# A change to a kernel

A Trainium2 kernel in Tile. Each change is traced through the code before it is run; then its result is given, and at the end why.

## The inputs

From the reference program:

~~~python
kernel_name = 'mk_adj_preln_d2_adj_256_fd6e89'
def setup_inputs(seed: int = 0):
    np.random.seed(seed)
    _w = jnp.asarray
    def _rec_inputs():
        import jax
        import jax.numpy as jnp
        _gk = jax.random.key(seed)
        x = -0.0002928 + 1 * jax.random.normal(jax.random.fold_in(_gk, 1), (16, 1024, 256), jnp.float32)
        _a = jax.random.bernoulli(jax.random.fold_in(_gk, 2), 0.0078125, (1024, 1024))
        _a = jnp.logical_or(_a, jnp.swapaxes(_a, -1, -2))
        _a = jnp.logical_or(_a, jnp.eye(1024, dtype=bool))
        _af = _a.astype(jnp.float32)
        _af = _af * jax.random.uniform(jax.random.fold_in(_gk, 3), (1024, 1024), jnp.float32, 0.05, 5.06092)
        adj = _af
        return x, adj
    x, adj = _rec_inputs()
    def _L0_gnn_setup():
        import jax, jax.numpy as jnp
        import numpy as np
        HEADS = 4
        key = jax.random.key(seed)
        k1, k2, k3 = jax.random.split(key, 3)
        B, N, C = (16, 1024, 256)
        x = jax.random.normal(k1, (B, N, C), dtype=jnp.float32)
        para = jnp.ones((1, C, 32, 32), dtype=jnp.float32)
        adj = jax.random.normal(k2, (N, N), dtype=jnp.float32)
        kv_w = jax.random.normal(k3, (C, 2 * C), dtype=jnp.float32) * 0.02
        return {'x': x, 'para': para, 'adj': adj, 'kv_w': kv_w}
    _L0_gnn_all = _L0_gnn_setup()
    _L0_gnn_in = {k: v for k, v in _L0_gnn_all.items() if k in ('para', 'kv_w', )}
    del _L0_gnn_all
    def _L1_gnn_setup():
        import jax, jax.numpy as jnp
        import numpy as np
        EPS = 1e-05
        def _batchnorm(x, gamma, beta):
            mu = jnp.mean(x, axis=0)
            var = jnp.var(x, axis=0)
            return (x - mu) * jax.lax.rsqrt(var + EPS) * gamma + beta
        key = jax.random.key(seed)
        ks = jax.random.split(key, 4)
        b, n, d, h, o = (32, 2048, 256, 512, 256)
        features = jax.random.normal(ks[0], (b, n, d), dtype=jnp.float32)
        A = jax.random.uniform(ks[1], (n, n), dtype=jnp.float32)
        lim1 = float(np.sqrt(6.0 / (d + h)))
        W1 = jax.random.uniform(ks[2], (h, d), minval=-lim1, maxval=lim1, dtype=jnp.float32)
        b1 = jnp.zeros((h,), jnp.float32)
        lim2 = float(np.sqrt(6.0 / (h + o)))
        W2 = jax.random.uniform(ks[3], (o, h), minval=-lim2, maxval=lim2, dtype=jnp.float32)
        b2 = jnp.zeros((o,), jnp.float32)
        g1 = jnp.ones((h,), jnp.float32)
        be1 = jnp.zeros((h,), jnp.float32)
        g2 = jnp.ones((o,), jnp.float32)
        be2 = jnp.zeros((o,), jnp.float32)
        return {'features': features, 'A': A, 'W1': W1, 'b1': b1, 'g1': g1, 'be1': be1, 'W2': W2, 'b2': b2, 'g2': g2, 'be2': be2}
    _L1_gnn_all = _L1_gnn_setup()
    _L1_gnn_in = {k: v for k, v in _L1_gnn_all.items() if k in ('W1', 'b1', 'g1', 'be1', 'W2', 'b2', 'g2', 'be2', )}
    del _L1_gnn_all
    return {
        "x": x,
        "adj": adj,
        "L0_gnn_para": _L0_gnn_in["para"],
        "L0_gnn_kv_w": _L0_gnn_in["kv_w"],
        "L1_gnn_W1": _L1_gnn_in["W1"],
        "L1_gnn_b1": _L1_gnn_in["b1"],
        "L1_gnn_g1": _L1_gnn_in["g1"],
        "L1_gnn_be1": _L1_gnn_in["be1"],
        "L1_gnn_W2": _L1_gnn_in["W2"],
        "L1_gnn_b2": _L1_gnn_in["b2"],
        "L1_gnn_g2": _L1_gnn_in["g2"],
        "L1_gnn_be2": _L1_gnn_in["be2"],
    }
~~~

## The kernel

This version passes the check below. Parts that the changes do not touch are left out, as marked.

~~~python
import math
from contextlib import ExitStack
import concourse.bass as bass
import concourse.tile as tile
from concourse import mybir
from concourse.bass import ts
from concourse.masks import make_identity
from concourse._compat import with_exitstack
F32 = mybir.dt.float32
AF = mybir.ActivationFunctionType
ALU = mybir.AluOpType
AX = mybir.AxisListType
PSUM = bass.MemoryType.PSUM
DRAM = bass.MemoryType.DRAM
P = 128
# ... lines 16 to 39 left out
):
    nc = tc.nc
    B, N, C = x.shape
    HD = C // HEADS
    F1 = W1.shape[0]
    NC = N // P
    CC = C // P
    FC = F1 // P
    NH = N // 512
    TT = B * N // 512
    SCALE = (1.0 + 1e-06) / (math.sqrt(HD) + 1e-06)
    const = ctx.enter_context(tc.tile_pool(name="fconst", bufs=1))
    dram = ctx.enter_context(tc.tile_pool(name="fdram", bufs=1, space=DRAM))
# ... lines 53 to 59 stand in the diff
    z1_d = [dram.tile([P, FC, 512], F32, tag=f"fz1_{t}", name=f"fz1_{t}") for t in range(TT)]
    ident = const.tile([P, P], F32, tag="ident", name="f_ident")
    make_identity(nc, ident)
# ... lines 63 to 72 left out
    lasting = ctx.enter_context(tc.tile_pool(name="flasting", bufs=1))
# ... lines 74 to 79 left out
    class BatchNorm:
        def __init__(self, st, n, gamma, beta, name, offset=None):
            self.st, self.gamma, self.beta, self.offset = st, gamma, beta, offset
            self.mv = const.tile([P, n, 2], F32, tag=f"{name}_mv", name=f"f_{name}_mv")
            one = lambda k: const.tile([P, n], F32, tag=f"{name}_{k}", name=f"f_{name}_{k}")
            self.var, self.rstd, self.ms = one("var"), one("rstd"), one("ms")
            self.s, self.t = one("s"), one("t")
        def invert(self, f0, f1, triples=None):
            for f in range(f0, f1):
                nc.vector.bn_aggr(
                    self.mv[:, f, :],
                    self.st[:, f, :, :].rearrange("p t s -> p (t s)")
                    if triples is None
                    else triples,
                )
            at = slice(f0, f1)
            nc.vector.tensor_scalar_add(self.var[:, at], self.mv[:, at, 1], EPS)
            nc.gpsimd.tensor_tensor(
                self.rstd[:, at], self.var[:, at], mhalf[:, : f1 - f0], ALU.pow
            )
            if self.offset is not None:
                mean = self.mv[:, at, 0]
                nc.vector.tensor_add(mean, mean, self.offset[:, at])
                nc.vector.tensor_sub(mean, self.offset[:, at], mean)
        def affine(self, f0, f1):
            at = slice(f0, f1)
            nc.vector.tensor_mul(self.s[:, at], self.rstd[:, at], self.gamma[:, at])
            if self.offset is not None:
                for f in range(f0, f1):
                    one = slice(f, f + 1)
# ... lines 110 to 122 left out
    def relu_on(z, f2):
        for i in range(2):
            f = f2 + i
            nc.scalar.activation(
# ... lines 127 to 129 left out
                bias=bn1.t[:, f : f + 1],
                scale=bn1.s[:, f : f + 1],
# ... lines 132 to 142 left out
    with ExitStack() as stage:
        ps_s = stage.enter_context(tc.tile_pool(name="fps_s", bufs=3, space=PSUM))
        big = stage.enter_context(tc.tile_pool(name="fbig", bufs=1))
        two = stage.enter_context(tc.tile_pool(name="ftwo", bufs=2))
        w4 = stage.enter_context(tc.tile_pool(name="fw4", bufs=5))
        pp = stage.enter_context(tc.tile_pool(name="fpp", bufs=NC))
        ow = stage.enter_context(tc.tile_pool(name="fow", bufs=1))
        small = stage.enter_context(tc.tile_pool(name="fsmall", bufs=2))
        st1 = big.tile([P, FC, TT, 6], F32, tag="st1", name="f_st1")
        bn1.st = st1
        def load_x(b, step=NC):
# ... lines 154 to 159 left out
        adj_t = []
# ... lines 161 to 172 left out
        class Norm:
# ... lines 174 to 204 left out
            def stats(self, c0, c1):
                for c in range(c0, c1):
                    nc.vector.bn_stats(self.st[:, c, :], self.xt[:, c, :])
                for c in range(c0, c1):
                    nc.vector.bn_aggr(self.mv[:, c, :], self.st[:, c, :])
            def invert(self, c0=0, c1=NC):
                at = slice(c0, c1)
                nc.vector.tensor_scalar_add(self.var[:, at], self.mv[:, at, 1], EPS)
                nc.gpsimd.tensor_tensor(
                    self.rstd[:, at], self.var[:, at], mhalf[:, : c1 - c0], ALU.pow
                )
# ... lines 216 to 225 left out
            def relu(self, c0, c1, shifts=True):
# ... lines 227 to 230 left out
                for c in range(c0, c1):
                    nc.scalar.activation(
# ... lines 233 to 235 left out
                        bias=self.shift[:, c : c + 1],
                        scale=self.rstd[:, c : c + 1],
                        accum_out=None if self.sums is None else self.sums[:, c : c + 1],
                    )
        norms, hs, sums_of, cols, rows, ws = {}, {}, {}, {}, {}, {}
        def prepare_start(b):
            sums_of[b] = small.tile([P, NC], F32, tag="sums", name=f"f_sums_{b}")
# ... lines 243 to 248 left out
        def prepare_row(b):
# ... lines 250 to 271 left out
            w = w4.tile([P, N], F32, tag="w4", name="f_w_0_0")
            for g in range(NH):
                at = slice(512 * g, 512 * (g + 1))
                nc.scalar.activation(
                    w[:, at], first[:, at], AF.Abs, bias=cols[0][:, 0:1], scale=0.5 / C
# ... lines 277 to 279 left out
            for g in range(NH):
                at = slice(512 * g, 512 * (g + 1))
                nc.vector.scalar_tensor_tensor(
                    w[:, at], w[:, at], 1.0, adj_t[0][:, at], ALU.subtract, ALU.mult
                )
            ws[0, 0] = w
        def weights(b, c):
            differences(b, c)
            masked(b, c)
        def differences(b, c, w=None):
            if w is None:
                w = w4.tile([P, N], F32, tag="w4", name=f"f_w_{b}_{c}")
            nc.scalar.activation(
                w, rows[b], AF.Abs, bias=cols[b][:, c : c + 1], scale=0.5 / C
# ... lines 294 to 299 stand in the diff
        hTs = {}
        def turn_h(b, queue=nc.gpsimd):
            hTs[b] = []
            for d in range(CC):
                t = pp.tile([P, 4, NC, 32], F32, tag="acc", name=f"f_hQ_{b}_{d}", bufs=2)
                nc.vector.transpose(
                    t.rearrange("p k c r -> p c k r"),
                    hs[b][:, :, ts(d, P)].rearrange("p c (k i) -> p c k i", k=4),
                )
                to = pp.tile([P, N], F32, tag="p", name=f"f_hT_{b}_{d}")
                for a in range(4):
                    for k in range(4):
                        queue.dma_start(
                            to[ts(k, 32), ts(a, 32 * NC)],
                            t[ts(a, 32), k].rearrange("i c r -> i (c r)"),
                        )
                hTs[b].append(to)
        def graph(b, between):
            gps = [ps_s.tile([P, N], F32, tag="s", name=f"f_gps_{b}_{d}") for d in range(CC)]
            hT = None
            para_t = []
            for c in range(NC):
                for step in between.get(c, ()):
                    step()
                if c == 5:
                    for d in range(CC):
                        t = w4.tile([P, N], F32, tag="w4", name=f"f_para_{b}_{d}")
# ... lines 327 to 344 left out
            kT = big.tile([P, CC, N], F32, tag="kT", name=f"f_kT_{b}")
            qT = big.tile([P, CC, N], F32, tag="qT", name=f"f_qT_{b}")
# ... lines 347 to 352 left out
            for d in range(CC):
# ... lines 354 to 363 left out
                nc.scalar.copy(kT[:, d, :], ps)
                queries(d)
            for step in values(b, hT, v):
                step()
            return qT, kT, v
        def values(b, hT, v):
            copies = []
            for c4 in range(0, NC, 4):
# ... lines 372 to 380 left out
                        )
                copies.append(
# ... lines 383 to 392 stand in the diff
        def pair_sums(b, n0, n1):
            n = n1 - n0
            a = h_pairs(b, n0, n1)
            t = pp.tile([P, 4, 2, P], F32, tag="p", name=f"f_gs_{b}_{n0}")
            s1, s2, s3, s4 = (t[:, q, :n] for q in range(4))
            nc.vector.tensor_sub(s3, a(0, 0), a(1, 0))
            nc.vector.tensor_add(s1, a(1, 0), a(1, 1))
            nc.vector.tensor_sub(s2, s1, a(0, 0))
            nc.vector.tensor_sub(s4, a(0, 1), s2)
            nc.gpsimd.dma_start(
                gs_d[b][:, 4 * n0 : 4 * n1].rearrange("p (s n) q -> p s n q", s=4), t[:, :, :n]
            )
        def turn_h_aside(b):
            for d in range(CC):
                t = pp.tile([P, 4, NC, 32], F32, tag="p", name=f"f_hQ_{b}_{d}")
                nc.vector.transpose(
                    t.rearrange("p k c r -> p c k r"),
                    hs[b][:, :, ts(d, P)].rearrange("p c (k i) -> p c k i", k=4),
                )
                to = hT_d[b][d].rearrange("(k i) n -> i k n", k=4)
                for a in range(4):
                    nc.gpsimd.dma_start(
                        to[:, :, ts(a, 32 * NC)],
                        t[ts(a, 32)].rearrange("i k c r -> i k (c r)"),
# ... lines 417 to 441 stand in the diff
                nc.sync.dma_start(t, hT_d[b][d])
# ... lines 443 to 461 stand in the diff
            def make_t1(n):
                t1[n] = part_w(n, 0, 1)
                nc.vector.tensor_sub(t1[n], t1[n], part_w(n, 0, 0))
            def make_t2(n):
                nc.vector.tensor_sub(t2[n], part_w(n, 1, 1), t1[n])
            def make_t4(n):
                t4[n] = part_w(n, 1, 0)
                nc.vector.tensor_sub(t4[n], t4[n], t2[n])
            x = ps_t.tile([P, 512], F32, tag="t", name=f"f_gpsx_{b}")
            m7 = ps_o.tile([P, 512], F32, tag="o", name=f"f_gps7_{b}")
            c_of = {(d, g): gps[d][:, ts(g, 512)] for d in range(CC) for g in range(NH)}
            def one(ps, left, right, n, more=True, fresh=False):
                nc.tensor.matmul(
                    ps,
                    left,
                    right,
                    start=fresh and n == 0,
                    stop=(n == PAIRS - 1),
                    skip_group_check=more,
                )
# ... lines 482 to 559 stand in the diff
            kt1 = part(0, 1)
            nc.vector.tensor_sub(kt1, kt1, part(0, 0))
            nc.vector.tensor_sub(kt4, part(1, 0), kt2)
# ... lines 563 to 571 stand in the diff
            class Seven:
                def __init__(self, name, n, c, turned):
# ... lines 574 to 582 left out
                def product(self, m):
                    w = lambda i, k: kvw_t[:, k, ts(2 * self.n + i, P)]
                    s = lambda q: sums[:, self.n, q]
                    left, right = {
# ... lines 587 to 589 left out
                        4: (w(1, 1), kt4),
                        5: (s(0), kt1),
                        6: (s(1), kt2),
                        7: (s(2), kt3),
                    }[m]
                    ps, more = self.ps["x" if m in (1, 3, 5, 6) else m], m in (3, 5, 6)
                    if not self.turned:
                        nc.tensor.matmul(
                            ps, left, right, start=not more, stop=True, skip_group_check=more
                        )
                        return
                    for n in range(4):
                        nc.tensor.matmul(
                            ps[:, n],
                            right[:, ts(n, P)],
                            left,
                            start=not more and n == 0,
# ... lines 607 to 611 left out
                def add(self, i, j, m):
# ... lines 613 to 618 left out
            V.add(0, 0, 2)
# ... lines 620 to 622 left out
            for d in range(CC):
                nc.vector.tensor_mul(qT[:, d, :], both(d), qT[:, d, :])
            V.product(7)
            V.product(5)
            V.copy(1, 1)
# ... lines 628 to 633 stand in the diff
            norm.invert(4, NC)
            V.product(4)
            V.product(3)
            V.copy(0, 1)
            V.add(1, 0, 4)
            K = Seven("k", 0, lambda i, j: kT[:, i, ts(j, 512)], False)
# ... lines 640 to 643 left out
            K.add(0, 0, 2)
# ... lines 645 to 650 left out
            if last:
                for step in todo:
                    step()
# ... lines 654 to 660 left out
            def late():
                K.add(1, 0, 7)
                K.add(1, 1, 7)
                K.add(1, 0, 4)
            if last:
                late()
# ... lines 667 to 676 stand in the diff
                    for e in range(2):
                        rows_e = slice(e * HD, (e + 1) * HD)
                        nc.tensor.matmul(
                            ps[:, e, :],
                            kT[rows_e, pair, ts(m, P)],
                            qT[rows_e, pair, ts(g, 512)],
# ... lines 683 to 685 left out
                    p = pp.tile([P, 2, 512], F32, tag="p", name=f"f_p_{b}_{s}_{m}")
                    nc.scalar.activation(p, ps, AF.Exp)
                    p_of[s, m] = p
                    if m == 1:
                        acc = pp.tile(
                            [P, 2, 512], F32, tag="acc", name=f"f_acc_{b}_{s}", bufs=2
                        )
                        nc.vector.tensor_add(acc, p_of[s, 0], p)
                        acc_of[s] = acc
                    elif m == 3:
                        odd = ow.tile([P, 2, 16, 32], F32, tag="sums", name=f"f_sums_{b}_{s}")
# ... lines 697 to 702 left out
                    if m == 5 and within:
                        within()
# ... lines 705 to 710 stand in the diff
                nc.vector.transpose(
                    t.rearrange("p e j i -> p (e j i)"),
                    acc_of.pop(s).rearrange("p e q -> p (e q)"),
                )
                if pair == 0:
                    red_of[g] = small.tile(
                        [P, HEADS // 2, 2, 16], F32, tag="red", name=f"f_red_{b}_{g}", bufs=1
                    )
                nc.vector.tensor_reduce(red_of[g][:, pair], t, AX.X, ALU.add)
            def values(s):
                g, pair = steps[s]
                o_of[s] = ps_o.tile([P, 512], F32, tag="o", name=f"f_o_{b}_{s}")
                for m in range(NC):
                    p = p_of.pop((s, m))
# ... lines 725 to 732 left out
                if pair == 0:
                    oT_of[g] = ow.tile(
# ... lines 735 to 740 left out
            def finish(g):
                kept = {}
                def collect():
# ... lines 744 to 748 left out
                def invert():
                    t = small.tile([32, HEADS // 2, 2, 16], F32, tag="rec", name=f"f_rec_{b}_{g}")
                    every = t.rearrange("p h e j -> p (h e j)")
                    nc.vector.tensor_reduce(every, kept["parts"], AX.X, ALU.add)
                    nc.vector.reciprocal(every, every)
                    nc.vector.tensor_tensor(most, most, every, ALU.max)
                    nc.vector.tensor_tensor(least, least, every, ALU.min)
                    kept["rec"] = t
                def spread():
                    t = small.tile([P, HEADS // 2, 4, 4], F32, tag="recs", name=f"f_recs_{b}_{g}")
                    for a in range(4):
                        nc.scalar.copy(
                            t[ts(a, 32)].rearrange("p h j c -> p h c j"),
                            kept["rec"][:, :, a // 2].rearrange("p h (c j) -> p h c j", c=4),
                        )
                    kept["recs"] = t
                def scale():
                    oT = oT_of.pop(g)
                    blocks = oT.rearrange("p h j c i -> p (h j c) i")
                    nc.vector.tensor_mul(
                        blocks,
                        blocks,
                        kept["recs"]
                        .rearrange("p h j c -> p (h j c)")
                        .unsqueeze(2)
                        .to_broadcast([P, 16 * HEADS // 2, 32]),
                    )
                    t = ow.tile(
                        [P, HEADS // 2, 4, 4, 32],
                        F32,
                        tag="att" if g == 0 else "oT",
                        name=f"f_att_{b}_{g}",
                        bufs=1 if g == 0 else 2,
                    )
                    for a in range(4):
                        for j in range(4):
                            nc.sync.dma_start(
                                t[ts(j, 32), :, a].rearrange("r h c i -> r h (c i)"),
                                oT[ts(a, 32), :, j].rearrange("r h c i -> r h (c i)"),
                            )
                    kept["att"] = t
                def add():
                    here = xr[b][:, 4 * g : 4 * g + 4, :].rearrange("p c (h i) -> p c h i", i=32)
                    nc.vector.tensor_add(
                        here, here, kept["att"].rearrange("p h a c i -> p c (h a) i")
                    )
                return [collect, invert, spread, scale, add]
            first = finish(0)
            collect, invert, spread, scale, add = first
            for i in range(len(steps)):
# ... lines 799 to 811 stand in the diff
        def third_tiles(b, k):
            return [
                pp.tile([P, 2, 512], F32, tag="p", name=f"f_t{k}_{b}_{i}") for i in range(KH // 2)
            ]
        def make_thirds(b):
            made = [third_tiles(b, k) for k in range(3)]
            for i in range(KH // 2):
# ... lines 819 to 821 left out
                nc.vector.tensor_sub(made[1][i], b22, b12)
                nc.vector.tensor_sub(b12, b12, b11)
                nc.vector.tensor_sub(made[0][i], b22, b12)
                nc.vector.tensor_sub(made[2][i], made[0][i], b21)
            for k in range(3):
# ... lines 827 to 835 stand in the diff
        def h_part(h1, i, k):
            return h1[:, KH * k : KH * (k + 1), ts(i, P)]
        def sums_of_h(b, h1):
            def pair_of_sums(n):
                return pp.tile([P, 2, KH, P], F32, tag="acc", name=f"f_hs{n}_{b}", bufs=2)
            a = lambda i, k: h_part(h1, i, k)
            s12, s34 = pair_of_sums(1), pair_of_sums(3)
            s1, s2, s3, s4 = s12[:, 0], s12[:, 1], s34[:, 0], s34[:, 1]
# ... lines 844 to 846 left out
            nc.vector.tensor_sub(s4, a(0, 1), s2)
            return s1, s2, s3, s4
        def linear1(b, h1, thirds, between, made=None):
            def a(i, k):
                return h_part(h1, i, k)
            s1, s2, s3, s4 = made or sums_of_h(b, h1)
            def product(ps, left, right, more=False):
                for m in range(KH):
                    nc.tensor.matmul(
                        ps,
                        left[:, m, :],
# ... lines 858 to 870 left out
            else:
                spare = [
                    t[:, i]
                    for t in (
                        ow.tile([P, 2, 512], F32, tag="oT", name=f"f_u{n}_{b}", bufs=2)
# ... lines 876 to 881 left out
            agg = [
                w4.tile([P, CC, 512], F32, tag="w4", name=f"f_aggT_{b}_{g}") for g in range(NH)
# ... lines 884 to 900 left out
            m4 = new(4)
# ... lines 902 to 909 left out
        def make_w1_sums():
            t = pp.tile([P, 4, FH * P], F32, tag="p", name="f_w1s")
            s1, s2, s3, s4 = (t[:, n, :] for n in range(4))
# ... lines 913 to 917 left out
        def make_key_sums():
            t = pp.tile([P, 8, P], F32, tag="acc", name="f_kvs", bufs=2)
            for n in range(2):
                s1, s2, s3, s4 = (t[:, 4 * n + q] for q in range(4))
# ... lines 922 to 933 left out
            t4 = pp.tile([P, 2, 512], F32, tag="acc", name=f"f_zt4_{b}", bufs=2)
# ... lines 935 to 953 left out
            def both(ps):
                return [ps[:, i, :] for i in range(FH)]
            c = {
                (i, j): w4.tile([P, FH, 512], F32, tag="w4", name=f"f_z1_{b}_{i}{j}")
# ... lines 958 to 973 left out
            def stats(i, j):
                for n in range(FH):
                    nc.vector.bn_stats(st1[:, FH * i + n, NH * b + j, :], c[i, j][:, n, :])
# ... lines 977 to 1012 left out
                z = w4.tile([P, 2, 512], F32, tag="w4", name=f"f_z1_{t}_{f2}")
# ... lines 1014 to 1148 left out
        with tc.manual_schedule(engines={ENG.PE, ENG.Activation, ENG.DVE, ENG.Pool, ENG.SP}):
            BY_VECTOR = 6
            HALF = NC // 2
            sums_of[0] = small.tile([P, NC], F32, tag="sums", name="f_sums_0")
# ... lines 1153 to 1173 left out
            w1n = w4.tile([P, FC, C], F32, tag="w4", name="f_w1n")
# ... lines 1175 to 1178 left out
            qkv = graph(
                0,
                {
# ... lines 1182 to 1195 left out
                    3: [
                        lambda: weights(0, 5),
# ... lines 1198 to 1200 left out
                    4: [
                        lambda: weights(0, 6),
                        lambda: weights(0, 7),
# ... lines 1204 to 1214 left out
            )
            make_w1_sums()
            make_key_sums()
# ... lines 1218 to 1227 stand in the diff
                        hooks[3].append(roots)
                else:
# ... lines 1230 to 1248 stand in the diff
                }
                if b == 0:
                    scale = [lambda m=m: scale_adj(m) for m in range(NC)]
                    between[3].insert(0, roots_row)
# ... lines 1253 to 1267 stand in the diff
                        thirds = make_thirds(b)
                if b + 2 < B:
                    made = None
                    if b > 0:
                        made = sums_of_h(b, norm.h)
                        todo.pop(0)()
                    linear1_all(
                        b,
                        norm.h,
                        thirds,
# ... lines 1278 to 1284 stand in the diff
                    kept_h = norm.h
                    again(b + 1)
                else:
                    w2T = lasting.tile([P, FC, C], F32, tag="w2T", name="f_w2T")
# ... lines 1289 to 1301 stand in the diff
                            ps = pool.tile([P, 2, CC, P], F32, tag=tag, name=f"f_w2ps_{n}")
                            for d in range(2):
                                for f in range(CC):
# ... lines 1305 to 1308 left out
                                w2T[:, 2 * n : 2 * n + 2, :].rearrange("p d c -> p (d c)"),
                                ps.rearrange("p d f q -> p (d f q)"),
                            )
# ... lines 1312 to 1318 stand in the diff
                        pass
                    made = []
                    linear1_all(
                        b - 1,
                        kept_h,
                        thirds,
# ... lines 1325 to 1327 left out
                        lambda: made.extend(sums_of_h(b, norm.h)),
                    )
                    linear1_all(b, norm.h, thirds, nothing, nothing, nothing, made=made)
    with ExitStack() as stage:
        io = stage.enter_context(tc.tile_pool(name="fio", bufs=NH * (AHEAD - 3) + 1))
        big = stage.enter_context(tc.tile_pool(name="fbig2", bufs=1))
        xts = {}
        HOMES = [(io, "x1", None)] * NH
        def load_x1(b, homes=None, places=None):
            xts[b] = []
            for h in range(NH):
# ... lines 1339 to 1348 left out
        with tc.manual_schedule(engines={ENG.PE, ENG.Activation, ENG.DVE, ENG.Pool, ENG.SP}):
# ... lines 1350 to 1368 left out
            def stats(t, c):
                nc.vector.bn_stats(st2[:, c, t, :], place(t, c))
            sums = lasting.tile([P, 4, 2, P], F32, tag="w2n", name="f_w2s")
# ... lines 1372 to 1416 left out
                def m1(self):
                    self.x = bank(f"f_zx_{self.p}", ps_x)
                    self.mult(self.x, a(0, 0), self.b[0, 0], True)
                def m2(self):
                    ps = bank(f"f_zm2_{self.p}")
                    self.mult(ps, a(0, 1), self.b[1, 0], True)
                    self.add(0, 0, ps)
                def m6(self):
                    self.mult(self.x, sums[:, 1], self.t2)
# ... lines 1426 to 1430 left out
                def m3(self):
                    self.mult(self.x, sums[:, 3], self.b[1, 1])
                def m4(self):
                    self.mult(self.m, a(1, 1), self.t4)
# ... lines 1435 to 1449 left out
            def plain(t, ps, f2):
                for c in range(CC):
                    product(ps[c], t, c, f2)
# ... lines 1453 to 1584 left out
            def finish(b, c):
                if b + 1 < B:
                    ready[b, c] = z2[:, c, b, :]
                    scaled(ready[b, c], ready[b, c], c, by_scalar(b, c))
                else:
                    ready[b, c] = io.tile([P, N], F32, tag="x1", name=f"f_zo_{c}")
                    for g in range(NH):
                        scaled(ready[b, c][:, ts(g, 512)], last[g, c], c, by_scalar(b, c))
# ... lines 1593 to 1677 left out
):
    nc = tc.nc
    B, N, C = x.shape
    HD = C // HEADS
    F1 = W1.shape[0]
    NC = N // P
    CC = C // P
    FC = F1 // P
    NH = N // 512
    TT = B * N // 512
    SCALE = (1.0 + 1e-06) / (math.sqrt(HD) + 1e-06)
    const = ctx.enter_context(tc.tile_pool(name="const", bufs=1))
    dram = ctx.enter_context(tc.tile_pool(name="dram", bufs=1, space=DRAM))
    ps_s = ctx.enter_context(tc.tile_pool(name="ps_s", bufs=2, space=PSUM))
# ... lines 1692 to 1723 left out
    with ExitStack() as stage:
        big = stage.enter_context(tc.tile_pool(name="big", bufs=1))
        two = stage.enter_context(tc.tile_pool(name="two", bufs=2))
        w4 = stage.enter_context(tc.tile_pool(name="w4", bufs=3))
        pp = stage.enter_context(tc.tile_pool(name="pp", bufs=8))
        ptp = stage.enter_context(tc.tile_pool(name="ptp", bufs=3))
        small = stage.enter_context(tc.tile_pool(name="small", bufs=3))
# ... lines 1731 to 1735 left out
        adj_t = big.tile([P, NC, N], F32, tag="adj", name="adj_t")
# ... lines 1737 to 1742 left out
        w1n = w4.tile([P, FC, C], F32, tag="w4", name="w1n")
# ... lines 1744 to 1750 left out
        def layernorm_relu(xt, name, sums=None):
# ... lines 1752 to 1775 left out
            sums = small.tile([P, NC], F32, tag="sums", name=f"sums_{b}")
# ... lines 1777 to 1798 left out
                w = w4.tile([P, N], F32, tag="w4", name=f"w_{b}_{c}")
# ... lines 1800 to 1813 left out
            kT = big.tile([P, CC, N], F32, tag="kT", name=f"kT_{b}")
# ... lines 1815 to 1826 left out
            qT = big.tile([P, CC, N], F32, tag="qT", name=f"qT_{b}")
# ... lines 1828 to 1844 left out
        def scores(b, pair, quarter, j, qT, kT, group):
            c = 2 * quarter + j
            for e in range(2):
                rows = slice(e * HD, (e + 1) * HD)
                s = ps_s.tile([P, N], F32, tag="s", name=f"s_{b}_{pair}_{c}_{e}")
                for g in range(NH):
                    nc.tensor.matmul(
                        s[:, ts(g, 512)],
                        qT[rows, pair, ts(c, P)],
                        kT[rows, pair, ts(g, 512)],
                        start=True,
                        stop=True,
                    )
                i = 2 * j + e
                nc.vector.tensor_reduce(
                    group["nmax"][:, i : i + 1], s, AX.X, ALU.max, negate=True
                )
                p = pp.tile([P, N], F32, tag="p", name=f"p_{b}_{pair}_{c}_{e}")
                nc.scalar.activation(
                    p,
                    s,
                    AF.Exp,
                    bias=group["nmax"][:, i : i + 1],
                    accum_out=group["sums"][:, i : i + 1],
                )
                group["p"][i] = p
# ... lines 1871 to 1922 left out
                aggT = w4.tile([P, CC, 512], F32, tag="w4", name=f"aggT_{b}_{g}")
# ... lines 1924 to 1936 left out
                    z = w4.tile([P, 2, 512], F32, tag="w4", name=f"z1_{t}_{f2}")
# ... lines 1938 to 1973 left out
        drow = w4.tile([P, N], F32, tag="w4", name="drow")
# ... lines 1975 to 2000 left out
                    "sums": small.tile([P, 4], F32, tag="psum", name=f"psum_{b}_{n}"),
# ... lines 2002 to 2019 left out
    with ExitStack() as stage:
        big = stage.enter_context(tc.tile_pool(name="big2", bufs=1))
# ... lines 2022 to 2052 left out
        s2, t2 = batchnorm_affine(st2, CC, g2_t, be2_t, "bn2")
# ... lines 2054 to 2078 left out
def kernel(**inputs):
# ... lines 2080 to 2086 left out
    for name in _INS:
        a = _np.ascontiguousarray(inputs[name])
        arrays[f"in_{name}_dram"] = a
        args.append(nc.dram_tensor(f"in_{name}_dram", a.shape, _mybir.dt.from_np(a.dtype), kind="ExternalInput").ap())
    for i, (shape, dtype) in enumerate(_OUTS):
        dt = _mybir.dt.from_np(_np.dtype(dtype))
        args.append(nc.dram_tensor(f"out_{i}_dram", shape, dt, kind="ExternalOutput").ap())
# ... lines 2094 to 2098 left out
~~~

## The check

Each version is built for the chip and then run in the instruction-level simulator with its race detector on. The run must end, and the outputs must be finite and agree with the reference within bounds. A version can fail by a data race, a semaphore race, a deadlock, NaN or inf, wrong values, a read of memory that it has not written, or a refusal by the build. The simulator fills memory that was never written with NaN and refuses most reads of bytes that still belong to an earlier tile. Tile gives a tile its slot at its first write; tiles of one tag take their slots in the order in which the code first writes them, while other ready work may be reordered; a deadlock over slots is found when the kernel is built.

## Change 1, to the kernel above

~~~diff
--- before.py
+++ after.py
@@ -53,7 +53,7 @@
     x1_d = [dram.tile([N, C], F32, tag=f"fx1_{b}", name=f"fx1_{b}") for b in range(B)]
     row_d = [dram.tile([N], F32, tag=f"frow_{b}", name=f"frow_{b}") for b in range(B)]
     hT_d = [dram.tile([CC, P, N], F32, tag=f"fhT_{b}", name=f"fhT_{b}") for b in range(B)]
-    gs_d = [dram.tile([P, 12, P], F32, tag=f"fgs_{b}", name=f"fgs_{b}") for b in range(B)]
+    gs_d = [dram.tile([P, 4 * NC // 2, P], F32, tag=f"fgs_{b}", name=f"fgs_{b}") for b in range(B)]
     w1s_d = dram.tile([P, 4, FC * P // 2], F32, tag="fw1s", name="fw1s")
     kvs_d = dram.tile([P, 8, P], F32, tag="fkvs", name="fkvs")
     t_d = [dram.tile([P, 4, 512], F32, tag=f"ft_{k}", name=f"ft_{k}") for k in range(3)]
@@ -294,6 +294,12 @@
             )
             nc.scalar.activation(w, w, AF.Tanh)
             ws[b, c] = w
+        def masked_aside(b, c):
+            now = small.tile([P, 1], F32, tag="now", name=f"f_now_{b}_{c}")
+            nc.vector.memset(now, -1.0)
+            w = ws[b, c]
+            nc.scalar.activation(w, w, AF.Identity, bias=now)
+            nc.gpsimd.tensor_mul(w, w, adj_t[c])
         def masked(b, c):
             w = ws[b, c]
             nc.vector.scalar_tensor_tensor(w, w, 1.0, adj_t[c], ALU.subtract, ALU.mult)
@@ -383,10 +389,9 @@
                     lambda c4=c4, ps=ps: nc.scalar.copy(v[:, c4 : c4 + 4, :], ps)
                 )
             return copies
-        PLAIN = 2
-        PAIRS = (NC - PLAIN) // 2
+        PAIRS = NC // 2
         def h_pairs(b, n0, n1):
-            view = hs[b][:, PLAIN + 2 * n0 : PLAIN + 2 * n1, :].rearrange(
+            view = hs[b][:, 2 * n0 : 2 * n1, :].rearrange(
                 "p (n k) c -> p n k c", k=2
             )
             return lambda i, k: view[:, :, k, ts(i, P)]
@@ -417,25 +422,17 @@
                     )
         def graph_seven(b, left, norm, load_more, last):
             gps = [ps_s.tile([P, N], F32, tag="s", name=f"f_gps_{b}_{d}") for d in range(CC)]
-            add0, collect, invert, spread, scale, add1 = left
-            h = hs[b]
-            def plain(c):
-                w = ws.pop((b, c))
-                for d in range(CC):
-                    for g in range(NH):
-                        nc.tensor.matmul(
-                            gps[d][:, ts(g, 512)],
-                            h[:, c, ts(d, P)],
-                            w[:, ts(g, 512)],
-                            start=(c == 0),
-                            stop=(c == PLAIN - 1),
-                        )
-            w7 = pp.tile([P, N], F32, tag="acc", name=f"f_w_{b}_7", bufs=2)
-            rest = pp.tile([P, 2, 512], F32, tag="acc", name=f"f_kt4_{b}", bufs=2)
-            sums_h = ow.tile([P, 4, 2, P], F32, tag="sums", name=f"f_gs_{b}")
-            sums_c = rest[:, 0].rearrange("p (s q) -> p s q", s=4)
+            collect, invert, spread, scale, add1 = left
+            for c in range(4):
+                assert (b, c) in ws
+            w4th = w4.tile([P, N], F32, tag="w4", name=f"f_w_{b}_4")
+            w5th = pp.tile([P, N], F32, tag="acc", name=f"f_w_{b}_5", bufs=2)
+            rest = pp.tile([P, 2, 4, P], F32, tag="acc", name=f"f_gsr_{b}", bufs=2)
+            sums_h = ow.tile([P, 4, 2, P], F32, tag="att", name=f"f_gs_{b}")
+            later = [pp.tile([P, N], F32, tag="p", name=f"f_w_{b}_{c}") for c in (6, 7)]
             nc.sync.dma_start(sums_h, gs_d[b][:, 0:8].rearrange("p (s n) q -> p s n q", s=4))
-            nc.sync.dma_start(sums_c, gs_d[b][:, 8:12])
+            sums_r = rest.rearrange("p n s q -> p (n s) q").rearrange("p (s n) q -> p s n q", s=4)
+            nc.sync.dma_start(rest.rearrange("p n s q -> p (n s) q"), gs_d[b][:, 8:16])
             hT = []
             for d in range(CC):
                 t = pp.tile([P, N], F32, tag="p", name=f"f_hT_{b}_{d}")
@@ -443,19 +440,19 @@
                 hT.append(t)
             qT = big.tile([P, CC, N], F32, tag="qT", name=f"f_qT_{b}")
             nc.sync.dma_start(qT, para_v)
-            load_more()
+            load_more(0, 2)
             kT = big.tile([P, CC, N], F32, tag="kT", name=f"f_kT_{b}")
             v = big.tile([P, NC, C], F32, tag="v", name=f"f_v_{b}")
             room = kT.rearrange("p d (h k) -> p (d h) k", h=2)
             diffs = v.rearrange("p (n k) c -> p n (k c)", n=4)
             a = h_pairs(b, 0, PAIRS)
             def s_of(q):
-                return [sums_h[:, q, n] for n in range(2)] + [sums_c[:, q]]
+                return [sums_h[:, q, n] for n in range(2)] + [sums_r[:, q, n] for n in range(2)]
             s1, s2, s3, s4 = (s_of(q) for q in range(4))
             def part_w(n, k, j):
-                return ws[b, PLAIN + 2 * n + k][:, ts(j, 512)]
-            t2 = [diffs[:, 2 * n] for n in range(2)] + [room[:, 3]]
-            t3 = [diffs[:, 2 * n + 1] for n in range(2)] + [room[:, 1]]
+                return ws[b, 2 * n + k][:, ts(j, 512)]
+            t2 = [diffs[:, 0], diffs[:, 2], room[:, 3], diffs[:, 3]]
+            t3 = [diffs[:, 1], diffs[:, 3], room[:, 1], diffs[:, 1]]
             t1, t4 = [None] * PAIRS, [None] * PAIRS
             def make_t3(n):
                 nc.vector.tensor_sub(t3[n], part_w(n, 1, 1), part_w(n, 0, 1))
@@ -482,78 +479,80 @@
             def m1(n):
                 one(x, a(0, 0)[:, n], part_w(n, 0, 0), n, False, True)
             def m2(n):
-                one(c_of[0, 0], a(0, 1)[:, n], part_w(n, 1, 0), n)
+                one(c_of[0, 0], a(0, 1)[:, n], part_w(n, 1, 0), n, False, True)
             def m3(n):
-                one(c_of[0, 1], s4[n], part_w(n, 1, 1), n)
+                one(c_of[0, 1], s4[n], part_w(n, 1, 1), n, False, True)
             def m4(n):
-                one(c_of[1, 0], a(1, 1)[:, n], t4[n], n)
+                one(c_of[1, 0], a(1, 1)[:, n], t4[n], n, False, True)
             def m5(n):
                 one(x, s1[n], t1[n], n)
             def m6(n):
                 one(x, s2[n], t2[n], n)
             def m_7(n):
                 one(m7, s3[n], t3[n], n, False, True)
-            differences(b, 2)
-            differences(b, 3)
-            differences(b, 4)
-            masked(b, 2)
-            masked(b, 3)
+            for n in range(2):
+                m1(n)
+            for n in range(2):
+                m2(n)
+            for n in range(2):
+                m3(n)
+            differences(b, 4, w4th)
+            differences(b, 5, w5th)
             collect()
-            invert()
-            masked(b, 4)
-            plain(0)
-            differences(b, 5)
-            make_t3(0)
-            make_t1(0)
-            make_t2(0)
-            spread()
-            masked(b, 5)
-            plain(1)
-            differences(b, 6)
-            differences(b, 7, w7)
-            m1(0)
-            m2(0)
-            make_t4(0)
-            m3(0)
-            m_7(0)
-            m1(1)
-            make_t3(1)
-            masked(b, 6)
-            m2(1)
-            m4(0)
-            m_7(1)
-            m3(1)
-            make_t1(1)
-            make_t2(1)
+            differences(b, 6, later[0])
+            differences(b, 7, later[1])
             sums = big.tile([P, 2, 4, P], F32, tag="row", name=f"f_kvs_{b}")
             nc.sync.dma_start(sums.rearrange("p m n q -> p (m n) q"), kvs_d)
-            scale()
-            masked(b, 7)
+            for n in range(2):
+                make_t3(n)
+                make_t1(n)
+                make_t2(n)
+            make_t4(0)
+            make_t4(1)
+            masked(b, 4)
+            masked(b, 5)
+            masked(b, 6)
+            m_7(0)
+            m_7(1)
+            m4(0)
+            m4(1)
             m1(2)
+            m2(2)
+            m1(3)
             nc.scalar.copy(room[:, 0], x)
             make_t3(2)
             make_t1(2)
             make_t2(2)
-            m2(2)
+            masked(b, 7)
+            m_7(2)
+            m3(2)
             m6(0)
             m6(1)
-            make_t4(1)
+            m2(3)
+            invert()
+            spread()
             make_t4(2)
-            m_7(2)
-            m3(2)
+            make_t3(3)
+            make_t1(3)
+            make_t2(3)
+            make_t4(3)
+            scale()
+            m3(3)
+            m4(2)
             m6(2)
+            m_7(3)
+            m6(3)
             nc.scalar.copy(room[:, 2], x)
-            m4(1)
-            m4(2)
+            m4(3)
             for n in range(PAIRS):
                 m5(n)
             nc.scalar.copy(room[:, 1], x)
-            add0()
             norm.stats(0, 4)
             norm.invert(0, 4)
             nc.vector.tensor_add(room[:, 2], room[:, 2], m7)
-            t23 = ow.tile([P, 2, 512], F32, tag="att", name=f"f_kt23_{b}")
-            kt2, kt3, kt4 = t23[:, 0], t23[:, 1], rest[:, 1]
+            t23 = ow.tile([P, 2, 512], F32, tag="sums", name=f"f_kt23_{b}")
+            kt4 = pp.tile([P, 2, 512], F32, tag="acc", name=f"f_kt4_{b}", bufs=2)[:, 0]
+            kt2, kt3 = t23[:, 0], t23[:, 1]
             part = lambda k, j: hT[k][:, ts(j, 512)]
             nc.vector.tensor_sub(kt3, part(1, 1), part(0, 1))
             nc.vector.tensor_add(kt2, kt3, part(0, 0))
@@ -563,9 +562,9 @@
             norm.shifts(0, 4)
             nc.vector.tensor_add(room[:, 3], room[:, 1], m7)
             both = lambda d: room[:, 2 * d : 2 * d + 2].rearrange("p n k -> p (n k)")
-            for d in range(CC):
-                nc.vector.tensor_add(both(d), both(d), gps[d])
-            for c in range(PLAIN, NC):
+            nc.vector.tensor_add(both(0), both(0), gps[0])
+            nc.vector.tensor_add(room[:, 2], room[:, 2], gps[1][:, 0:512])
+            for c in range(NC):
                 ws.pop((b, c))
             def relu_queries(d):
                 nc.scalar.activation(qT[:, d, :], qT[:, d, :], AF.Relu, scale=-SCALE)
@@ -628,6 +627,7 @@
             add1()
             leave(b - 1)
             arrive(b + 1)
+            load_more(2, 3)
             V.add(1, 0, 7)
             V.add(1, 1, 7)
             norm.stats(4, NC)
@@ -667,10 +667,10 @@
             else:
                 todo.insert(0, late)
             return (qT, kT, v), todo
-        def attention(b, qT, kT, v, hooks):
+        def attention(b, qT, kT, v, hooks, aside):
             steps = [(g, pair) for g in range(NH) for pair in range(HEADS // 2)]
             p_of, acc_of, odd_of, oT_of, o_of, red_of = {}, {}, {}, {}, {}, {}
-            def scores(s, within=None, before_last=()):
+            def scores(s, within=None, before_last=(), after_last=()):
                 g, pair = steps[s]
                 for m in range(NC):
                     ps = ps_s.tile([P, 2, 512], F32, tag="s", name=f"f_s_{b}_{s}_{m}")
@@ -705,6 +705,8 @@
                 for step in before_last:
                     step()
                 nc.vector.tensor_add(acc_of[s], acc_of[s], flat)
+                for step in after_last:
+                    step()
             def partial(s):
                 g, pair = steps[s]
                 t = odd_of.pop(s)
@@ -799,13 +801,18 @@
                 scores(
                     i,
                     collect if i == 2 else None,
-                    [*hooks.get(i, ()), *([invert, spread] if i == 2 else [])],
+                    [
+                        *([add] if i == 3 else []),
+                        *hooks.get(i, ()),
+                        *([invert, spread] if i == 2 else []),
+                    ],
+                    aside.get(i, ()),
                 )
                 partial(i)
                 if i == 2:
                     scale()
                 values(i)
-            return [add] + finish(1)
+            return finish(1)
         KH = NC // 2
         def block(k, j):
             return ahatT[:, KH * k : KH * (k + 1), ts(j, 512)]
@@ -827,9 +834,9 @@
                 for i in range(KH // 2):
                     nc.sync.dma_start(t_d[k][:, 2 * i : 2 * i + 2, :], made[k][i])
             return made
-        def load_thirds(b):
-            made = [third_tiles(b, k) for k in range(3)]
-            for k in range(3):
+        def load_thirds(b, k0=0, k1=3):
+            made = {k: third_tiles(b, k) for k in range(k0, k1)}
+            for k in range(k0, k1):
                 for i in range(KH // 2):
                     nc.sync.dma_start(made[k][i], t_d[k][:, 2 * i : 2 * i + 2, :])
             return made
@@ -1218,10 +1225,14 @@
             prepare_row(1)
             diagonal()
             for b in range(B):
-                hooks = {}
+                hooks, aside = {}, {}
                 if b + 1 < B:
-                    for c in range(2):
-                        hooks.setdefault(c, []).append(lambda c=c: weights(b + 1, c))
+                    for c in range(2 if b == 0 else 4):
+                        if b == 0:
+                            hooks.setdefault(c, []).append(lambda c=c: weights(b + 1, c))
+                            continue
+                        hooks.setdefault(c, []).append(lambda c=c: differences(b + 1, c))
+                        aside[c] = [lambda c=c: masked_aside(b + 1, c)]
                     if b == 0:
                         for m in range(NC):
                             hooks.setdefault(m // 2, []).append(lambda m=m: column_sums(m))
@@ -1230,19 +1241,19 @@
                     hooks[0] = [lambda norm=norm: norm.relu(4, NC, False)]
                     w2n = lasting.tile([P, CC, F1], F32, tag="w2n", name="f_w2n")
                     nc.sync.dma_start(w2n, W2.rearrange("(c p) f -> p c f", p=P))
-                left = attention(b, *qkv, hooks)
+                left = attention(b, *qkv, hooks, aside)
                 def more(c):
                     return lambda: weights(b + 1, c)
                 norm = Norm(xr[b], f"b{b}")
                 between = {
                     0: [
-                        lambda: turn_h(b + 1), more(2), left[0], left[1], left[2], more(3),
-                        left[3], left[4], more(4),
+                        lambda: turn_h(b + 1), more(2), left[0], left[1], more(3),
+                        left[2], left[3], more(4),
                     ],
                     1: [more(5)],
                     2: [more(6), lambda: norm.stats(0, 4)],
                     3: [more(7)],
-                    4: [left[5], lambda: norm.stats(4, NC), norm.invert],
+                    4: [left[4], lambda: norm.stats(4, NC), norm.invert],
                     6: [lambda: norm.relu(0, 4)],
                     "late": [lambda: norm.relu(4, 6), lambda: norm.relu(6, NC)],
                     8: [lambda: leave(b), lambda: arrive(b + 2)],
@@ -1253,15 +1264,15 @@
                     between[4] = scale[:3] + between[4] + [scale[3]]
                 if b + 1 < B:
                     more_loads = {}
-                    def load_more():
+                    def load_more(k0, k1):
                         if 0 < b < B - 2:
-                            more_loads["thirds"] = load_thirds(b)
+                            more_loads.update(load_thirds(b, k0, k1))
                     if b == 0:
                         qkv = graph(b + 1, between)
                         todo = []
                     else:
                         qkv, todo = graph_seven(b + 1, left, norm, load_more, b + 2 == B)
-                        thirds = more_loads.get("thirds")
+                        thirds = more_loads
                     if b == 0:
                         for step in scale[4:]:
                             step()
@@ -1278,7 +1289,7 @@
                         lambda: ([step() for step in todo], prepare_start(b + 2)),
                         lambda: (prepare_end(b + 2), pair_sums(b + 2, 0, 2)),
                         lambda: (prepare_row(b + 2), again(b + 1)),
-                        turning=lambda: (pair_sums(b + 2, 2, 3), turn_h_aside(b + 2)),
+                        turning=lambda: (pair_sums(b + 2, 2, 4), turn_h_aside(b + 2)),
                         made=made,
                     )
                 elif b + 1 < B:
@@ -1289,13 +1300,13 @@
                     def first():
                         norm.stats(0, 4)
                         norm.invert(0, 4)
+                        left[2]()
                         left[3]()
-                        left[4]()
                     def second():
                         norm.shifts(0, 4)
                         norm.relu(0, 4, False)
                     def third():
-                        left[5]()
+                        left[4]()
                         norm.stats(4, NC)
                         norm.invert(4, NC)
                         for n, (pool, tag) in enumerate(((ps_o, "o"), (ps_t, "t"))):
@@ -1312,7 +1323,7 @@
                         norm.shifts(4, NC)
                         norm.relu(4, NC, False)
                         leave(b)
-                    for step in left[:3]:
+                    for step in left[:2]:
                         step()
                     thirds = load_thirds(b)
                     def nothing():
~~~

### Trace

1. The diff in order:
 - `gs_d` grows from 12 to `4*NC//2` = 16 rows.
 - `masked_aside` is new. It uses `small` tag "now" [P,1], a DVE memset, an ACT Identity and a Pool multiply.
 - `PAIRS` becomes 4 and `h_pairs` starts at chunk 0.
 - `graph_seven` loses `plain`. `w4th` is on "w4", `w5th` and `rest` on "acc", `sums_h` on "att", `later` on "p".
 - t2/t3 places change, and m2, m3 and m4 become fresh. The product order is rewritten. `t23` goes to "sums", `kt4` is a third "acc" tile, and the gps additions shrink.
 - `load_more` is split (0,2) and (2,3).
 - `attention` takes `aside`, its inner `scores` takes `after_last`, and `add` is performed at i == 3. `finish(1)` leaves five steps.
 - `load_thirds` returns a dict. Hooks run for c in 0..3 when b > 0, and `left` indices shift. `pair_sums(b + 2, 2, 4)` replaces (2,3).

2. Do the stored sums match what is loaded? `pair_sums(b,0,2)` writes rows 0:8 and (2,4) writes 8:16, each in (s n) order with s=4, n=2. The tile is [P,4,2,P], and `t[:, :, :n]` is full at n=2. The load fills the flat eight rows of `rest`; `sums_r` re-reads them as "(s n)". Thus `sums_r[:, q, n]` is sum q of pair 2+n. Row 15 is within 16. Chunks 0..3 and 4..7 of h are read, and the old calls read 2..5 and 6..7, so no chunk is needed earlier than before.

3. Who supplies the weights? `graph_seven(b + 1)` runs only for b >= 1, and `attention(b)` then registers `differences(b + 1, c)` for c = 0..3 with `aside[c]`. The assert finds all four keys. For b = 0 only c = 0,1 are made, and `graph` takes `more(2)` to `more(7)`. Chunks 4 to 7 come from `differences(b, c, w)`, which stores into `ws` even with a given tile, followed by `masked` 4, 5, 6 and 7.

4. `masked_aside`: `now` is memset to -1.0 before ACT reads it, so w becomes w-1, then `w*adj_t[c]`. That equals `(w - 1) * adj`. Both Pool operands are in SBUF; the Trainium skill's GPSIMD page bars only PSUM. The same tile is written by ACT and then Pool; Tile tracks both. "now" has two slots, and c = 2 waits only for ACT's use at c = 0, earlier in program order. Growth is a few bytes per partition.

5. Slots of "w4" (five): ws 0..3 take four, `w4th` the fifth. Must one of the four free first? No: nothing else in the printed `graph_seven` asks for "w4". The z1 and agg tiles of the previous linear1 are finished by instructions that precede this attention.

6. Slots of "p" (eight): hT takes 2, thirds k=0,1 take 4 (`KH // 2` = 2 each), `later` takes 2, total 8. Could `load_more(2, 3)` hang? It needs two more. `later` is last read by m5(3), m4(3) and m6(3), all issued on PE before V's products, and none of them needs third k=2. The slots free.

7. Slots of "acc" (two): `rest` is first written by DMA, `w5th` by ACT. `kt4` is third. `w5th` ends with m4(2) and m5's use of pair 2 is in `w4th`; PE reaches m4(2) without kt4. DVE's `kt4` write waits on PE work already issued, so no cycle. Afterwards `sums_of_h` needs both slots; the kt4 tile holds one, as the old `rest` did.

8. Tags "att" and "sums" have one slot. `sums_h` in "att" waits for the att tile of g == 0, whose reader `add` now runs in step 3, inside attention. If `add0` had stayed later, the DMA would block; it did not stay. `t23` in "sums" waits for odd of step 3, released by `partial(3)`. Other users of those tags in linear1 may stand in omitted lines; they cannot be decided.

9. In-place products: is an operand overwritten before its reader?
 - `make_t1(n)` overwrites w(n,0,1) after `make_t3(n)` has read it, for n = 0, 1, 2, 3.
 - `make_t4(n)` overwrites w(n,1,0). m2(0), m2(1) precede make_t4(0); m2(2) precedes make_t4(2); m2(3) precedes make_t4(3).
 - m1 and m3 read w(n,0,0) and w(n,1,1), never overwritten.

10. Aliases: `t3[3]` is diffs 1, also `t3[0]`; `t2[3]` is diffs 3, also `t3[1]`. m_7(0) and m_7(1) come before make_t3(3) and make_t2(3), and t2[0], t2[1] are diffs 0 and 2, so m6(0), m6(1) are untouched. For pair 2, t2 is room 3 and t3 is room 1; m_7(2) and m6(2) precede the copy into room 1 and the add into room 3.

11. PSUM: gps[0] spans two banks, c_of[0,0] and c_of[0,1]; c_of[1,0] has its own bank. m2(0), m3(0), m4(0) now have start set, each once in its bank. x starts with m1(0); m1 to n=3 is copied to room 0, m6(0..3) to room 2, m5(0..3) to room 1. m7 starts at m_7(0). The old c_of[1,1] bank is never written now: is it read? Only `gps[0]` and `gps[1][:, 0:512]` are, so no.

12. Sums: room 0 = m1+m2, room 1 = m1+m6+m5+m3, room 2 = m1+m6+m7+m4 and room 3 = m1+m6+m5+m7, with room 3 formed before m3 joins room 1. These are the four Winograd quarters over all eight chunks.

13. Can queues block each other? PE's m1(2), m2(2), m1(3) need masked 4, 5, 6, all DVE-earlier than any wait on them. masked(7) follows make_t2(2), which needs no later PE work. m2(3) needs masked(7). make_t4(3) needs m2(3). ACT's room 2 copy needs m6(3), which needs make_t2(3). `spread` sits before that copy and needs only `invert` and `collect`. No cycle appears. The "row" DMA for kvs follows differences(b,7), the last reader of rows.

14. `left` is [collect, invert, spread, scale, add]. The `between` dict uses 0,1 then 2,3 then 4; the last branch uses [:2], 2, 3, 4. Each matches the old step, and the g = 0 add precedes norm.stats(0,4) in all cases.

15. `thirds` is now a dict with keys 0,1,2, filled by both calls for 0 < b < B-2; at the tail `load_thirds(b)` makes all three. Its indexing is in omitted lines; `thirds[k]` works with it, and nothing printed unpacks it.

16. The riskiest new access is the reuse of diffs 1 and 3 for pair 3; it is closed by m_7(0) and m_7(1) standing before make_t3(3). Remaining doubt lies in unprinted uses of the dict and of the single-slot tags. The forecast is a pass.

Verdict before the run: it passes the check (chance of passing: 82 in 100).

### Result

The version passed the check. It also gave the right result on a Trainium2 chip.

## Why change 1 passed

A near version read memory that it had not written, or went out of bounds:

~~~text
RuntimeError: Attempt to read data for psum tensor f_gps_2_1_1770 (id: 112) accessed memory that's potentially conflicting with
  - f_s_1_3_6_1723 (line 676, id: 108)
~~~

From that version to this one:

~~~diff
--- before.py
+++ after.py
@@ -563,6 +563,6 @@
             nc.vector.tensor_add(room[:, 3], room[:, 1], m7)
             both = lambda d: room[:, 2 * d : 2 * d + 2].rearrange("p n k -> p (n k)")
-            for d in range(CC):
-                nc.vector.tensor_add(both(d), both(d), gps[d])
+            nc.vector.tensor_add(both(0), both(0), gps[0])
+            nc.vector.tensor_add(room[:, 2], room[:, 2], gps[1][:, 0:512])
             for c in range(NC):
                 ws.pop((b, c))
~~~

The easiest place to break was `gps[1]`, a "s" tile of P by N. N = 1024 fp32 makes two 2 KiB banks (512 fp32 per bank, per the Trainium skill's PSUM page).

Before the change, `plain(0)` and `plain(1)` wrote all four halves of `gps`, so `both(d)` plus `gps[d]` read only written bytes. The change removes `plain`. Now `m2`, `m3` and `m4` write `c_of[0, 0]`, `c_of[0, 1]` and `c_of[1, 0]`, each opened by `fresh` at n == 0. Nothing writes `c_of[1, 1]`.

Two lines keep this right: `nc.vector.tensor_add(both(0), both(0), gps[0])` and the addition that reads only `gps[1][:, 0:512]`. `room[:, 3]` needs no term from `gps`, since it is already m1+m6+m5+m7.

The near version differs only here and reads all of `gps[d]`. Its message names `f_gps_2_1_1770`, which is `gps[1]` for b = 2, against `f_s_1_3_6_1723`, a score tile of the same tag. That fits the unwritten right half still belonging to the earlier tile.

The deciding rule comes from the stated check and its message: most reads of bytes that still belong to an earlier tile are refused, and this `tensor_add` is one of them. On the chip the near version is not run; stale scores would likely enter `kT`.

The trace in hindsight. The forecast was right. Step 11 decided it: it counted the banks, found `c_of[1, 1]` unwritten and tested both readers of `gps`, which is the near version's fault. Step 12 adds that the fourth quarter needs no such term.

Step 6 is false in part: "last read by m5(3), m4(3) and m6(3)". `m6(3)` reads `t2[3]`, which is `diffs[:, 3]` inside `v`; the `later` tiles end with `m4(3)` and `m5(3)`. The count of eight "p" slots (2 + 4 + 2) stands. Step 2 is also false where it says that no chunk is needed earlier than before: the first `pair_sums` call now reads chunks 0 and 1, which the old calls never read. That does no harm, because the call still follows `prepare_end(b + 2)`.

Step 5 on the earlier z1 and agg tiles, step 8 on other users of the single-slot tags and step 15 on the indexing of `thirds` rested on left-out lines. The pass settles them for the simulator, and the chip result was right.

To carry over. When a change removes the matmuls that filled a whole PSUM tile, list which halves the remaining products write and check that every later addition reads only those halves.
